# A change to a kernel

A Trainium2 kernel in raw Bass. Each change is traced through the code before it is run; then its result is given, and at the end why.

## The inputs

From the reference program:

~~~python
kernel_name = 'mk_adj_ffn_d2_adj_r2_2b304d'
~~~

The reference program's inputs, by name, type and shape:

~~~text
x: float32 [8192, 128]
adj: int32 [8192, 8192]
L0_gnn_W: float32 [128, 128]
L0_gnn_a: float32 [256, 1]
L0_ffn_W_gat: float32 [128, 16]
L0_ffn_att_src: float32 [4, 4]
L0_ffn_att_dst: float32 [4, 4]
L0_ffn_b_gat: float32 [16]
L0_ffn_ln_gamma: float32 [16]
L0_ffn_ln_beta: float32 [16]
L0_ffn_W1: float32 [4, 128, 256]
L0_ffn_b1: float32 [4, 256]
L0_ffn_W2: float32 [4, 256, 128]
L0_ffn_b2: float32 [4, 128]
L0_ffn_edge_index: int32 [2, 524288]
L1_gnn_W1: float32 [128, 128]
L1_gnn_b1: float32 [128]
L1_gnn_W2: float32 [128, 128]
L1_gnn_Ww: float32 [1, 128]
L1_gnn_bw: float32 [1]
L1_ffn_router_w: float32 [8, 128]
L1_ffn_w1: float32 [8, 341, 128]
L1_ffn_w2: float32 [8, 128, 341]
L1_ffn_w3: float32 [8, 341, 128]
~~~

## The kernel

This version passes the check below. Parts that the changes do not touch are left out, as marked.

~~~python
import math
from contextlib import ExitStack
import concourse.bass as bass
from concourse import mybir
ALU = mybir.AluOpType
ACT = mybir.ActivationFunctionType
AX = mybir.AxisListType
F32 = mybir.dt.float32
BF16 = mybir.dt.bfloat16
I32 = mybir.dt.int32
U16 = mybir.dt.uint16
U8 = mybir.dt.uint8
FP8 = mybir.dt.float8e4
P = 128
BANK = 512
EPS = 1e-5
# ... lines 17 to 23 left out
class Chain:
    def __init__(self, eng, sem):
        self.eng, self.sem, self.n = eng, sem, 0
    def __call__(self, ins):
        self.n += 1
        ins.then_inc(self.sem, 1)
        self.eng.wait_ge(self.sem, self.n)
class Phase:
# ... lines 32 to 41 left out
    def sbuf(self, name, shape, dtype=F32):
        return self.stack.enter_context(self.nc.sbuf_tensor(f"{self.tag}_{name}", shape, dtype))
    def psum(self, name, shape, dtype=F32):
        return self.stack.enter_context(self.nc.psum_tensor(f"{self.tag}_{name}", shape, dtype))
    def sem(self, name):
        sem = self.nc.alloc_semaphore(f"{self.tag}_{name}")
        self.taken.append(sem.num)
# ... lines 49 to 55 stand in the diff
    step(nc.vector.tensor_scalar(mean, mean, 1.0 / width, None, ALU.mult))
    step(nc.vector.tensor_tensor(Y[:], X[:], mean.unsqueeze(2).to_broadcast([P, T, width]), ALU.subtract))
    step(nc.vector.tensor_tensor(work, Y[:], Y[:], ALU.mult))
    step(nc.vector.tensor_reduce(var, work, AX.X, ALU.add))
    step(nc.vector.tensor_scalar(var, var, 1.0 / width, EPS, ALU.mult, ALU.add))
    nc.vector.tensor_copy(rstd, var).then_inc(rsqrt_ready, 1)
# ... lines 62 to 67 stand in the diff
        with nc.Block() as block:
            @block.gpsimd
            def _(pool):
# ... lines 71 to 75 left out
def project_l0(nc, ident, x, W, a, H, WD, work, srow, scol, dcol, low, levels):
    N, D = x.shape
    T = N // P
    G = T // 4
    with Phase(nc, "pj0") as ph:
        X = ph.sbuf("X", [P, T, D])
        XT = ph.sbuf("XT", [P, T, D])
        Wt = ph.sbuf("W", [P, D])
        WT = ph.sbuf("WT", [P, D])
# ... lines 85 to 91 stand in the diff
        ones = ph.sbuf("ones", [2, P])
# ... lines 93 to 100 stand in the diff
        with nc.Block() as block:
            @block.sync
            def _(sp):
                sp.dma_start(Wt[:], W).then_inc(w_in, 16)
                sp.dma_start(Wlast[:], W[D - 1:D, :].to_broadcast([P, D])).then_inc(last_in, 16)
                for s in range(2):
# ... lines 107 to 113 stand in the diff
                dve.wait_ge(last_in, 16)
# ... lines 115 to 130 stand in the diff
                step(nc.vector.tensor_copy(scol[:], both[:, :, 0]))
                dve.sem_inc(scol_ok, 1)
                step(nc.vector.tensor_copy(dcol[:], both[:, :, 1]))
# ... lines 134 to 145 left out
                step(nc.vector.tensor_scalar(lev[:], lev[:], 1.0, 1.0 / REACH, ALU.add, ALU.mult))
                step(nc.vector.tensor_scalar(lev[:], lev[:], 1.0, float(MOST_LEVELS), ALU.add, ALU.min))
                step(nc.vector.tensor_copy(levels[:], lev[:]))
# ... lines 149 to 155 stand in the diff
                act.dma_start(srow[0:N, :].rearrange("(t p) o -> t (p o)", p=P), srows[:]).then_inc(s_out, 16)
                act.dma_start(srow[N:, :].rearrange("(t p) o -> t (p o)", p=P), srows[0:4, :]).then_inc(s_out, 16)
                act.wait_ge(s_out, 32)
            @block.tensor
            def _(pe):
                pe.wait_ge(w_in, 48)
# ... lines 162 to 179 stand in the diff
                nc.tensor.transpose(PS[0:2, 7, 0:P], ext[:], ident[:]).then_inc(ext_turned, 1)
                pe.wait_ge(diag_ok, 1)
                nc.tensor.matmul(PS[:, 7, P:P + 2], ones[:], diag[:], start=True, stop=True).then_inc(all_ok, 1)
def project_edges(nc, ident, x, X, W_gat, att_src, att_dst, XT, tab):
    N, D = x.shape
    T = N // P
    G = T // 4
    HE = W_gat.shape[1]
    NH, NE = att_src.shape
    with Phase(nc, "pj1") as ph:
        Y = ph.sbuf("Y", [P, T, D])
        E = ph.sbuf("E", [P, T, D])
        Wg = ph.sbuf("Wg", [P, HE])
# ... lines 193 to 199 stand in the diff
        xt_ok, xt_out, h_ok, tab_ok, tab_out = ph.sems("xt_ok", "xt_out", "h_ok", "tab_ok", "tab_out")
        with nc.Block() as block:
            @block.sync
            def _(sp):
                sp.dma_start(Y[:], x.rearrange("(t p) d -> p t d", p=P)).then_inc(x_in, 16)
                sp.dma_start(Wg[:], W_gat).then_inc(w_in, 16)
                for k, v in enumerate((att_src, att_dst)):
                    sp.dma_start(att[:, k, :], v.rearrange("(o h) e -> o (h e)", o=1).to_broadcast([P, HE])).then_inc(w_in, 16)
# ... lines 208 to 211 left out
            def _(dve):
                step = Chain(dve, dve_step)
                nc.vector.tensor_scalar(E[:], X[:], 0.0, None, ALU.min).then_inc(neg_ok, 1)
                dve.wait_ge(x_in, 16)
# ... lines 216 to 227 stand in the diff
                dve.wait_ge(w_in, 48)
                for k in range(2):
                    step(nc.vector.tensor_tensor(prod[:], hrow.rearrange("p (t c) -> p t c", t=T),
                                                 att[:, k, :].unsqueeze(1).to_broadcast([P, T, HE]), ALU.mult))
                    step(nc.vector.tensor_reduce(rows[:, :, HE + k * NH:HE + (k + 1) * NH],
                                                 prod[:].rearrange("p t (h e) -> p t h e", h=NH), AX.X, ALU.add))
                dve.sem_inc(tab_ok, 1)
            @block.scalar
            def _(act):
# ... lines 237 to 261 stand in the diff
                        ins = nc.tensor.transpose(PS[:, g % 2, k * P:(k + 1) * P], Y[:, 4 * g + k, :], ident[:])
                    ins.then_inc(xt_ok, 1)
                    if g:
                        turned(g - 1)
                        project(g - 1)
                turned(G - 1)
                project(G - 1).then_inc(h_ok, 1)
def split_rows(nc, step, pos, rows_per, inv_rows, neg_rows, gap, q_int, rest, flip, q_out, idx_out):
    step(nc.vector.tensor_scalar(q_int, pos, inv_rows, None, ALU.mult))
    step(nc.vector.scalar_tensor_tensor(out=rest, in0=q_int, scalar=neg_rows, in1=pos, op0=ALU.mult, op1=ALU.add))
    step(nc.vector.scalar_tensor_tensor(out=flip, in0=rest, scalar=0.0, in1=q_int, op0=ALU.is_lt, op1=ALU.subtract))
    step(nc.vector.scalar_tensor_tensor(out=q_out, in0=rest, scalar=rows_per, in1=flip, op0=ALU.is_ge, op1=ALU.subtract))
    return nc.vector.scalar_tensor_tensor(out=idx_out, in0=q_out, scalar=gap, in1=pos, op0=ALU.mult, op1=ALU.add)
def sort_edges(nc, ident, edge_index, N, rec, plan, self_idx, self_rec, ctl, endi, cont, repeat, runs):
    E = edge_index.shape[1]
    CE = E // P
# ... lines 278 to 285 left out
    with Phase(nc, "sort") as ph:
# ... lines 287 to 293 left out
        before = ph.sbuf("before", [P, P])
# ... lines 295 to 300 left out
        with Phase(nc, "pack") as pk:
# ... lines 302 to 312 left out
            e_in, made, z_ok, step_p, dve_step, cnt_ok, tot_ok, fill_ok, fill_out = pk.sems(
# ... lines 314 to 457 left out
        with Phase(nc, "count") as pc:
# ... lines 459 to 469 left out
            hot, counted, hist_ok, tot_ok, base_ok, dve_step, zero_ok = pc.sems(
                "hot", "counted", "hist_ok", "tot_ok", "base_ok", "dve_step", "zero_ok")
            same_hot, same_counted, same_ok = pc.sems("same_hot", "same_counted", "same_ok")
            runs_clear, runs_out = pc.sems("runs_clear", "runs_out")
            clear = pc.sbuf("clear", [P, CHUNK, runs.shape[1]])
            HC = CE // 2
            with nc.Block() as block:
# ... lines 477 to 480 left out
                def _(sp):
                    rows = runs.rearrange("(p t) c -> p t c", p=P)
                    sp.wait_ge(runs_clear, 1)
                    with sp.Fori(0, LMAX // CHUNK) as i:
                        sp.dma_start(rows[:, bass.ds(i * CHUNK, CHUNK), :], clear[:]).then_inc(runs_out, 16)
# ... lines 486 to 542 left out
        with Phase(nc, "place") as pp:
# ... lines 544 to 560 left out
            hot, ttd, optd, ddd, hcopy, hupd, looked, placed, dve_step, id_ok = pp.sems(
# ... lines 562 to 668 left out
        pool.indirect_dma_start(rec, bass.IndirectOffsetOnAxis(ap=self_idx[:, f:f + 1], axis=0),
                                self_rec[:, f, :], None).then_inc(scat[f], 16)
# ... lines 671 to 701 left out
    T = score.shape[1]
# ... lines 703 to 714 left out
def gate_nodes(nc, ident, rec, tab, runs, ctl, endi, cont, repeat, b_gat, ln_gamma, ln_beta, gates, XT, W1, b1, W2, b2, y, YB, y_in):
    N, TW = tab.shape
    NE = gates.shape[1]
    HE = b_gat.shape[0]
    NH = HE // NE
    NF = N // P
    S = NH + HE
# ... lines 722 to 728 left out
    D, HID = W1.shape[1], W1.shape[2]
# ... lines 730 to 736 left out
    with Phase(nc, "gat") as ph:
# ... lines 738 to 740 left out
        after = ph.sbuf("after", [P, 2], I32)
        with Phase(nc, "runs") as pr:
# ... lines 743 to 758 left out
            first_in, after_in, after_ok, firsti_ok, rc_read, dve_step, ex_ok, exp_ok, run_ok, packed = pr.sems(
# ... lines 760 to 777 left out
            w_in, b2_clear, b2_in, b2_ok, h_ok, hid_ok, y_ok, y_used = pr.sems(
# ... lines 779 to 782 left out
            with nc.Block() as block:
# ... lines 784 to 823 left out
                def _(dve):
# ... lines 825 to 857 left out
                    with dve.Fori(0, pairs) as i:
                        step = LoopSteps(dve, dve_step, START + i * (2 * STEPS))
                        now = step.now
                        for b in range(2):
# ... lines 862 to 885 left out
                            dve.wait_ge(exp_ok, k + 1)
# ... lines 887 to 896 left out
                def _(act):
# ... lines 898 to 903 left out
                    def decays(k):
# ... lines 905 to 907 left out
                        nc.scalar.activation(decay[:, NH:S, 1:C1].rearrange("p (h e) c -> p h e c", h=NH),
                                             ex[:, 1].unsqueeze(2).to_broadcast([P, NH, NE, CK]), ACT.Exp).then_inc(exp_ok, 1)
                    def pack(i, b, k):
                        act.wait_ge(run_ok, k + 3)
                        act.wait_ge(rn_out[b], i * 16 + 16)
                        nc.scalar.copy(RN[b][:], RW[b][:, :, 1:C1].rearrange("p w c -> p c w")).then_inc(packed, 1)
                        act.wait_ge(packed, k + 3)
                        act.sem_inc(passed, 1)
                        act.dma_start(nv[:, bass.ds(k * CK, CK), :], RN[b][:]).then_inc(rn_out[b], 16)
                    def hidden(g, e):
                        for k in range(K):
                            act.wait_ge(h_ok, g * (NE * K) + e * K + k + 1)
                            nc.scalar.activation(HH[e % 2][k][:], HP[:, e % 2 * K + k, :], ACT.Gelu, bias=b1col[:, e, k:k + 1]).then_inc(hid_ok, 1)
                    def leave(g, e):
                        u, x = g * NE + e, (e - 1) % NE
                        act.wait_ge(y_ok, u + 1)
                        act.wait_ge(y_out[x], g * 16 + 16)
                        nc.scalar.copy(YS[x][:], YP[:, x % 2, :]).then_inc(y_used, 1)
# ... lines 926 to 928 left out
                    act.wait_ge(w_in, 16 * (1 + K + NE * K))
# ... lines 930 to 947 left out
                def _(pe):
                    def hidden(g, e):
                        for k in range(K):
# ... lines 951 to 953 left out
                            nc.tensor.matmul(HP[:, e % 2 * K + k, :], up[:, e, k * P:(k + 1) * P], XT[:, bass.ds(g * GQ, GQ), :],
                                             start=True, stop=True).then_inc(h_ok, 1)
                    def output(g, e):
# ... lines 957 to 965 left out
                        ins.then_inc(y_ok, 1)
                    pe.wait_ge(b2_ok, 1)
                    pe.sem_inc(y_ok, 1)
                    pe.wait_ge(w_in, 16 * (1 + K + NE * K))
# ... lines 970 to 980 left out
        with Phase(nc, "carry") as pc:
# ... lines 982 to 997 left out
            dve_step, ends_ok, turned_ok, ex_ok, exp_ok, handed_ok, back_ok, spread_ok, placed, run_in, counted = pc.sems(
                "dve_step", "ends_ok", "turned_ok", "ex_ok", "exp_ok", "handed_ok", "back_ok", "spread_ok", "placed", "run_in", "counted")
            with nc.Block() as block:
                @block.vector
                def _(dve):
# ... lines 1003 to 1028 left out
                    dve.wait_ge(exp_ok, 1)
# ... lines 1030 to 1036 left out
                def _(act):
                    act.wait_ge(ex_ok, 1)
                    nc.scalar.activation(ex[:], ex[:], ACT.Exp).then_inc(exp_ok, 1)
# ... lines 1040 to 1060 left out
                def _(pool):
                    nc.gpsimd.iota(count[:], pattern=[[1, P]], base=0, channel_multiplier=0,
                                   allow_small_or_imprecise_dtypes=True).then_inc(counted, 1)
                    for f in range(NF):
                        pool.indirect_dma_start(RE[:, f, :], None, runs, bass.IndirectOffsetOnAxis(ap=endi[:, f:f + 1], axis=0)).then_inc(run_in, 16)
                    pool.wait_ge(run_in, 16 * NF)
        with Phase(nc, "node") as pn:
# ... lines 1068 to 1075 left out
            agg = pn.sbuf("agg", [P, NF, HE])
            tmp = pn.sbuf("tmp", [P, NF, HE])
            small = pn.sbuf("small", [P, 3, NF])
# ... lines 1079 to 1084 left out
            same_in = pn.sem("same_in")
            par_in, dve_step, ex_ok, exp_ok, var_ok, sqrt_ok, top_ok, top_exp, gates_ok, gates_out = pn.sems(
                "par_in", "dve_step", "ex_ok", "exp_ok", "var_ok", "sqrt_ok", "top_ok", "top_exp", "gates_ok", "gates_out")
            with nc.Block() as block:
                @block.sync
                def _(sp):
                    for k, v in enumerate((b_gat, ln_gamma, ln_beta)):
                        sp.dma_start(par[:, k, :], v.rearrange("(o c) -> o c", o=1).to_broadcast([P, HE])).then_inc(par_in, 16)
                    sp.dma_start(lastrow[:], tab[N - 1:N, :].to_broadcast([P, TW])).then_inc(same_in, 16)
                    sp.dma_start(owna[:], tab.rearrange("(p f) c -> p f c", p=P)[:, :, HE + NH:TW]).then_inc(same_in, 16)
# ... lines 1095 to 1098 left out
                def _(dve):
# ... lines 1100 to 1104 left out
                    def row(k):
# ... lines 1106 to 1110 left out
                    step(nc.vector.tensor_tensor(owna[:], owna[:], lastrow[:, HE:HE + NH].unsqueeze(1).to_broadcast([P, NF, NH]), ALU.add))
# ... lines 1112 to 1115 left out
                    step(nc.vector.tensor_tensor(ex[:, 2], vl[:], mm[:], ALU.subtract))
                    step(nc.vector.tensor_tensor(ex[:, 0], RE[:, :, 0:NH], mm[:], ALU.subtract))
                    step(nc.vector.tensor_tensor(ex[:, 1], cm[:], mm[:], ALU.subtract))
                    dve.sem_inc(ex_ok, 1)
                    dve.wait_ge(exp_ok, 1)
# ... lines 1121 to 1126 left out
                    step(nc.vector.reciprocal(sm[:], sm[:]))
                    step(nc.vector.tensor_tensor(heads(agg[:]), heads(RE[:, :, 2 * NH:W]), over(ex[:, 0]), ALU.mult))
                    step(nc.vector.tensor_tensor(heads(tmp[:]), CE[:, S + NH:2 * S, :].rearrange("p (h e) f -> p f h e", h=NH), over(ex[:, 1]), ALU.mult))
                    step(nc.vector.tensor_tensor(agg[:], agg[:], tmp[:], ALU.add))
                    step(nc.vector.tensor_tensor(heads(tmp[:]), over(vl[:]), heads(lastrow[:, 0:HE].unsqueeze(1).to_broadcast([P, NF, HE])), ALU.mult))
                    step(nc.vector.tensor_tensor(agg[:], agg[:], tmp[:], ALU.add))
# ... lines 1133 to 1139 stand in the diff
                    step(nc.vector.tensor_scalar(sc[:], sc[:], 1.0 / NH, None, ALU.mult))
                    top_two(nc, step, sc[:], left[:], [sel[0][:], sel[1][:]], best, free[:])
                    nc.vector.tensor_tensor(g2[:, 1, :], best[:, 1, :], best[:, 0, :], ALU.subtract).then_inc(top_ok, 1)
                    dve.wait_ge(top_exp, 1)
                    step(nc.vector.tensor_scalar(g2[:, 0, :], g2[:, 1, :], 1.0, None, ALU.add))
                    step(nc.vector.reciprocal(g2[:, 0, :], g2[:, 0, :]))
# ... lines 1146 to 1150 left out
                def _(act):
                    act.wait_ge(ex_ok, 1)
                    nc.scalar.activation(ex[:], ex[:], ACT.Exp).then_inc(exp_ok, 1)
                    act.wait_ge(var_ok, 1)
                    nc.scalar.activation(small[:, 1, :], small[:, 2, :], ACT.Sqrt).then_inc(sqrt_ok, 1)
# ... lines 1156 to 1158 left out
class LoopSteps:
    def __init__(self, eng, sem, base=0):
        self.eng, self.sem, self.base, self.n = eng, sem, base, 0
    def __call__(self, ins):
        self.n += 1
        ins.then_inc(self.sem, 1)
        return self.base + self.n
    def now(self, ins):
        self.eng.wait_ge(self.sem, self(ins))
def attend_leaky(nc, adj, adjT, H, WD, srow, scol, dcol, low, levels, prop, ident, beside):
    D = prop.shape[2]
    T = prop.shape[1] - 4
    N = T * P
    D1 = D + 1
    RT = 4
    R = RT * P
# ... lines 1175 to 1192 left out
    with Phase(nc, "at0") as ph:
# ... lines 1194 to 1206 left out
        todo = ph.sbuf("todo", [P, T + RT])
        agg = ph.sbuf("agg", [P, R])
        res = ph.sbuf("res", [P, RT, D1])
        st = ph.sbuf("st", [P, 3, RT])
        mean = ph.sbuf("mean", [P, D])
# ... lines 1212 to 1216 left out
        start_ok, sum_ok, sum_out, mean_ok, mean_out, dve_step, passed = ph.sems(
            "start_ok", "sum_ok", "sum_out", "mean_ok", "mean_out", "dve_step", "passed")
        turned, relud, made, mult, agg_out, projected, res_out, ev_ok, exp_ok, q_ok, q_out = ph.sems(
            "turned", "relud", "made", "mult", "agg_out", "projected", "res_out", "ev_ok", "exp_ok", "q_ok", "q_out")
        h_ok, low_ok, s_in = ph.sems("h_ok", "low_ok", "s_in")
        copied = [ph.sem("copied_act"), ph.sem("copied_dve")]
        in_b = [ph.sem(f"in{b}") for b in range(NBUF)]
        stored = [ph.sem(f"stored{b}") for b in range(NAT)]
# ... lines 1225 to 1237 left out
        with nc.Block() as block:
# ... lines 1239 to 1242 left out
            def _(sp):
                def row(i):
# ... lines 1245 to 1250 left out
                def body(l, i, following):
# ... lines 1252 to 1255 left out
                    sp.dma_start(qs[:], row(i + 1)).then_inc(s_in, 16)
# ... lines 1257 to 1261 left out
                with sp.Fori(0, n) as l:
                    sp.wait_ge(q_ok, l * (NB + 1) + 1)
                    sp.sem_inc(passed, 1)
                    sp.dma_start(qs[:], row(0)).then_inc(s_in, 16)
# ... lines 1266 to 1269 left out
            def _(act):
                def level_start(l):
                    act.wait_ge(ev_ok, l + 1)
                    nc.scalar.activation(flat[:], flat[:], ACT.Exp, scale=0.01)
                    nc.scalar.activation(steep[:], ev[:], ACT.Exp, scale=0.99).then_inc(exp_ok, 1)
# ... lines 1275 to 1284 left out
                def copy(q, v):
                    c = v // VC
                    act.wait_ge(stored[c % NAT], q * (16 * C // NAT) + 16 * (c // NAT) + 16)
                    act.wait_ge(turned, q * V + v + 1 + NBUF * VC)
                    nc.scalar.copy(AT[c % NAT][:, 2 * (v % VC):2 * (v % VC) + 2, :], TP[v % 2][:]).then_inc(copied[0], 1)
# ... lines 1290 to 1293 left out
                def lift(q, e):
                    act.wait_ge(mult, q * V + NBUF)
                    act.wait_ge(projected, e + 1)
                    nc.scalar.copy(agg[:], OUT[:]).then_inc(agg_out, 1)
# ... lines 1298 to 1319 left out
            def _(dve):
                def level_start(l):
# ... lines 1322 to 1329 left out
                    dve.wait_ge(exp_ok, l + 1)
                    step.now(nc.vector.tensor_tensor(H[:], H[:], flat[:].unsqueeze(2).to_broadcast([P, T, D]), ALU.mult))
                    dve.sem_inc(h_ok, 1)
# ... lines 1333 to 1348 left out
                def copy(q, v):
                    c = v // VC
                    dve.wait_ge(stored[c % NAT], q * (16 * C // NAT) + 16 * (c // NAT) + 16)
                    dve.wait_ge(turned, q * V + v + 1 + NBUF * VC)
                    nc.vector.tensor_copy(AT[c % NAT][:, 2 * (v % VC):2 * (v % VC) + 2, :], TP[v % 2][:]).then_inc(copied[1], 1)
# ... lines 1354 to 1377 left out
                def level_end(l):
                    step = LoopSteps(dve, dve_step, START + AT_LEVEL + l * (AT_LEVEL + (NB + 1) * IN_BODY) + NB * IN_BODY)
                    finish(step, l * (NB + 1) + NB, slice(T, T + RT))
# ... lines 1381 to 1386 left out
                nc.vector.memset(enough[:, 0:RT], 0.0)
# ... lines 1388 to 1392 left out
                step(nc.vector.memset(todo[:], 1.0))
                step.now(nc.vector.memset(prop[:], 0.0))
                dve.wait_ge(sum_ok, 1)
                nc.vector.tensor_scalar(agg[:, 0:P], OUT[:, 0:P], 1.0 / N, None, ALU.mult).then_inc(sum_out, 1)
                dve.wait_ge(mean_ok, 1)
                nc.vector.tensor_copy(mean[:], RES[:, 0, 0, 0:D]).then_inc(mean_out, 1)
# ... lines 1399 to 1407 stand in the diff
                    c = v // VC
                    if v % VC == 0:
                        pe.wait_ge(in_b[c % NBUF], q * (64 * C // NBUF) + 64 * (c // NBUF) + 64)
                    x = copier((v - 2) % V)
                    pe.wait_ge(copied[x], q * PER_BLOCK[x] + (copies(v - 2)[x] if v >= 2 else copies(V + v - 2)[x] - PER_BLOCK[x]) + 1)
                def turn(v):
                    c = v // VC
                    for k in range(2):
                        for t in range(RT):
# ... lines 1417 to 1419 left out
                def multiply(q, e, v):
# ... lines 1421 to 1423 left out
                    for k in range(2):
                        u = 2 * v + k
                        ins = nc.tensor.matmul(OUT[:], H[:, u, :], PT[v % NBUF][:, k, :], start=(u == 0), stop=(u == T - 1))
                    ins.then_inc(mult, 1)
                def project(e):
                    pe.wait_ge(agg_out, e + 1)
                    pe.wait_ge(res_out, e + 1)
                    for t in range(RT):
                        ins = nc.tensor.matmul(RES[:, t // 2, t % 2, 0:D1], agg[:, t * P:(t + 1) * P], WD[:], start=True, stop=True)
# ... lines 1433 to 1444 left out
                for k in range(T):
                    ins = nc.tensor.matmul(OUT[:, 0:P], H[:, k, :], one[:], start=(k == 0), stop=(k == T - 1))
                ins.then_inc(sum_ok, 1)
                pe.wait_ge(sum_out, 1)
                nc.tensor.matmul(RES[:, 0, 0, 0:D], agg[:, 0:P], WD[:, 0:D], start=True, stop=True).then_inc(mean_ok, 1)
# ... lines 1450 to 1458 left out
                nested(pe, lambda l: (pe.wait_ge(h_ok, l + 1), pe.sem_inc(passed, 1)), body, lambda l: project(l * (NB + 1) + NB))
def project_l1(nc, X, H, work, row_w, dcol, low, levels, ident, W1, b1, W2, Ww, bw):
    T, D = X.shape[1], X.shape[2]
    G = T // 4
    HID = W1.shape[0]
    with Phase(nc, "pj2") as ph:
        FT = [ph.sbuf(f"FT{k}", [P, 4, D]) for k in range(2)]
        W = ph.sbuf("W", [HID, 2, D])
        wcol = ph.sbuf("wcol", [HID, 1])
# ... lines 1468 to 1474 stand in the diff
        diag = ph.sbuf("diag", [3, 3])
        ones = ph.sbuf("ones", [3, P])
        lev = ph.sbuf("lev", [1, 1])
        PS = ph.psum("ps", [P, 5, BANK])
        w_in, rep_ok, c_ok, c_out, var_ok, sqrt_ok, dve_step, h_ok, t_ok, t_out, d_ok = ph.sems(
            "w_in", "rep_ok", "c_ok", "c_out", "var_ok", "sqrt_ok", "dve_step", "h_ok", "t_ok", "t_out", "d_ok")
        ext_ok, turned_ok, diag_ok, all_ok, u_ok = ph.sems("ext_ok", "turned_ok", "diag_ok", "all_ok", "u_ok")
        with nc.Block() as block:
            @block.sync
            def _(sp):
                sp.dma_start(wcol[:], Ww.rearrange("o h -> h o")).then_inc(w_in, 16)
                sp.dma_start(W[:, 0, :], W1).then_inc(w_in, 16)
                sp.dma_start(W[:, 1, :], W2).then_inc(w_in, 16)
                sp.dma_start(bias[:, 0:1], b1.rearrange("(h o) -> h o", o=1)).then_inc(w_in, 16)
                sp.dma_start(bias[:, 1:2], bw.rearrange("(o c) -> o c", o=1).to_broadcast([P, 1])).then_inc(w_in, 16)
            @block.vector
            def _(dve):
                step = Chain(dve, dve_step)
                dve.wait_ge(w_in, 80)
                nc.vector.tensor_copy(wrep[:], wcol[:].to_broadcast([HID, P])).then_inc(rep_ok, 1)
# ... lines 1495 to 1507 stand in the diff
                step(nc.vector.tensor_scalar(scol[:], both[:, :, 0], bias[:, 2:3], None, ALU.add))
                step(nc.vector.tensor_copy(dcol[:], both[:, :, 1]))
# ... lines 1510 to 1525 left out
                step(nc.vector.tensor_scalar(row_w[:], scol[:], ext[:, 2:3], -LEVEL, ALU.subtract, ALU.max))
                dve.sem_inc(u_ok, 1)
# ... lines 1528 to 1534 stand in the diff
            def _(pe):
                pe.wait_ge(rep_ok, 1)
                for k in range(2):
# ... lines 1538 to 1546 stand in the diff
                            ins = nc.tensor.transpose(PS[:, g % 2, k * P:(k + 1) * P], H[:, 4 * g + k, :], ident[:])
                        ins.then_inc(t_ok, 1)
                    if g:
                        m = g - 1
                        pe.wait_ge(t_out, m + 1)
                        for t in range(4 * m, 4 * m + 4):
                            ins = nc.tensor.matmul(PS[:, 2, 2 * t:2 * t + 2], FT[m % 2][:, t % 4, :], c12[:], start=True, stop=True)
                        ins.then_inc(d_ok, 1)
# ... lines 1555 to 1558 left out
def attend_levels(nc, adjT, X, F, row_w, dcol, low, levels, ident):
    T, D = F.shape[1], F.shape[2]
# ... lines 1561 to 1570 left out
    with Phase(nc, "at1") as ph:
# ... lines 1572 to 1575 left out
        todo = ph.sbuf("todo", [P, T])
# ... lines 1577 to 1580 left out
        used, fin, dve_step, ev_ok, exp_ok, left_ok, part_ok, split_ok, passed = ph.sems(
            "used", "fin", "dve_step", "ev_ok", "exp_ok", "left_ok", "part_ok", "split_ok", "passed")
        in_b = [ph.sem(f"in{b}") for b in range(NBUF)]
# ... lines 1584 to 1593 left out
        with nc.Block() as block:
# ... lines 1595 to 1626 left out
            def _(act):
                def level_start(l):
                    act.wait_ge(ev_ok, l + 1)
                    nc.scalar.activation(ev[:], ev[:], ACT.Exp).then_inc(exp_ok, 1)
# ... lines 1631 to 1638 left out
            def _(dve):
                def level_start(l):
# ... lines 1641 to 1644 left out
                    dve.wait_ge(exp_ok, l + 1)
# ... lines 1646 to 1657 left out
                def finish(step, i, q, g, x):
# ... lines 1659 to 1670 left out
                    row = X[:, t, :].rearrange("p a d -> p (a d)")
# ... lines 1672 to 1685 left out
def route_l1(nc, ident, X, router_w, w1, w2, w3, up, gate, down, slots, tiles):
    T, D = X.shape[1], X.shape[2]
# ... lines 1688 to 1693 left out
    NJ = tiles.shape[2]
# ... lines 1695 to 1697 left out
    with Phase(nc, "rt") as ph:
        Y = ph.sbuf("Y", [P, T, D + 2])
        FT = [ph.sbuf(f"FT{b}", [P, 4, D]) for b in range(2)]
# ... lines 1701 to 1704 left out
        st6 = ph.sbuf("st6", [P, T, 6])
        small = ph.sbuf("small", [P, 4, T])
# ... lines 1707 to 1732 left out
        row = ph.sbuf("row", [1, 4, NJ])
        PS = ph.psum("ps", [P, 7, BANK])
        w_in, var_ok, sqrt_ok, dve_step, y_ok, t_ok, t_out, l_ok, ex_ok, exp_ok = ph.sems(
            "w_in", "var_ok", "sqrt_ok", "dve_step", "y_ok", "t_ok", "t_out", "l_ok", "ex_ok", "exp_ok")
        r_ok, r_out, turned, up_out, gate_out, down_out = ph.sems("r_ok", "r_out", "turned", "up_out", "gate_out", "down_out")
        made, pool_step, both_ok, rank_ok, dest_ok, again_ok, count_ok, zeroed = ph.sems(
            "made", "pool_step", "both_ok", "rank_ok", "dest_ok", "again_ok", "count_ok", "zeroed")
        scat = [[ph.sem(f"scat{k}_{s}") for s in range(NQ)] for k in range(2)]
        n_w = 2 + 2 * K
        with nc.Block() as block:
            @block.sync
            def _(sp):
                sp.dma_start(rw[:], router_w).then_inc(w_in, 16)
                for dst, w in ((W13[0], w1), (W13[1], w3)):
                    for k, (o, n) in enumerate(parts):
                        sp.dma_start(dst[0:n, :, k, :], w[:, o:o + n, :].rearrange("e h c -> h e c")).then_inc(w_in, 16)
                sp.dma_start(W2[:], w2.rearrange("e c h -> c e h")).then_inc(w_in, 16)
# ... lines 1750 to 1752 left out
                for e in range(NE):
                    n = sp.value_load(cnti[0:1, 0, e:e + 1], min_val=0, max_val=N)
                    sp.dma_start(slots[bass.ds(n + e * REGION, BANK), :].rearrange("(p q) c -> p q c", q=4), zero[:]).then_inc(zeroed, 16)
                sp.wait_ge(zeroed, 16 * (NE + 1))
            @block.gpsimd
            def _(pool):
# ... lines 1759 to 1774 left out
                def scatter(k, s):
                    for t in range(QT):
                        pool.indirect_dma_start(slots, bass.IndirectOffsetOnAxis(ap=dest[:, s, k, t:t + 1], axis=0),
                                                Y[:, s * QT + t, :], None).then_inc(scat[k][s], 16)
# ... lines 1779 to 1789 left out
            def _(pe):
# ... lines 1791 to 1801 left out
                def logits(s):
                    for h in range(GQ + 1):
                        g = s * GQ + h
                        if h < GQ:
                            pe.wait_ge(y_ok, g + 1)
                            if g >= 2:
                                pe.wait_ge(t_out, g - 1)
                            for k in range(4):
                                ins = nc.tensor.transpose(PS[:, g % 2, k * P:(k + 1) * P], Y[:, 4 * g + k, 0:D], ident[:])
                            ins.then_inc(t_ok, 1)
                        if h:
                            pe.wait_ge(t_out, g)
# ... lines 1814 to 1817 left out
                pe.wait_ge(w_in, 16 * n_w)
# ... lines 1819 to 1830 left out
            def _(act):
                act.wait_ge(r_ok, 1)
                nc.scalar.copy(rwT[:], PS[:, 6, 0:NE]).then_inc(r_out, 1)
                act.wait_ge(var_ok, 1)
                nc.scalar.activation(small[:, 2, :], small[:, 1, :], ACT.Sqrt).then_inc(sqrt_ok, 1)
                for s in range(NQ):
                    for g in range(s * GQ, (s + 1) * GQ):
                        act.wait_ge(t_ok, g + 1)
                        if g >= 2:
                            act.wait_ge(l_ok, g // GQ)
                        nc.scalar.copy(FT[g % 2][:], PS[:, g % 2, :].rearrange("p (t d) -> p t d", d=D)).then_inc(t_out, 1)
                    act.wait_ge(ex_ok, s + 1)
                    nc.scalar.activation(prob[:], prob[:], ACT.Exp).then_inc(exp_ok, 1)
# ... lines 1844 to 1851 left out
            def _(dve):
# ... lines 1853 to 1926 left out
                mean, var, rstd, odd = (small[:, k, :] for k in range(4))
# ... lines 1928 to 1952 left out
def experts(nc, tag, X, XT, G, hidden, up, down, gate=None, b1=None, b2=None, gates=None, out=None):
    T, D = X.shape[1], X.shape[2]
# ... lines 1955 to 1961 left out
    with Phase(nc, tag) as ph:
# ... lines 1963 to 1969 left out
        in_ok, one_ok, h_ok, silu_ok, hid_ok, y_ok, y_used, x_out = ph.sems(
# ... lines 1971 to 2067 left out
def experts_routed(nc, ident, X, F, hidden, weights, slots, tiles, y, out):
    T, D = X.shape[1], X.shape[2]
# ... lines 2070 to 2081 left out
    with Phase(nc, "ex1") as ph:
# ... lines 2083 to 2094 left out
        turned, xs_ok, h_ok, silu_ok, hid_ok, y_ok, ys_ok, meta_ok, passed, x_out = ph.sems(
# ... lines 2096 to 2101 left out
        with nc.Block() as block:
# ... lines 2103 to 2186 left out
            def _(act):
# ... lines 2188 to 2191 left out
                def copy(j, b):
                    act.wait_ge(turned, j + 1)
                    nc.scalar.copy(XS[b][:], TP[:]).then_inc(xs_ok, 1)
# ... lines 2195 to 2250 left out
def combine_l0(nc, X, gates, y, YB, y_in):
    T, D = X.shape[1], X.shape[2]
# ... lines 2253 to 2257 left out
    with Phase(nc, "cmb") as ph:
        G = ph.sbuf("G", [P, T, NE])
# ... lines 2260 to 2282 left out
def graph_network(nc, x, adj, L0_gnn_W, L0_gnn_a, L0_ffn_W_gat, L0_ffn_att_src, L0_ffn_att_dst, L0_ffn_b_gat,
# ... lines 2284 to 2286 left out
    N, D = x.shape
    T = N // P
    NE0, NE1 = L0_ffn_W1.shape[0], L1_ffn_w1.shape[0]
    HID1 = L1_ffn_w1.shape[1]
    NH, HE = L0_ffn_att_src.shape[0], L0_ffn_b_gat.shape[0]
    CHUNK = 32
    LMAX = (-(-(L0_ffn_edge_index.shape[1] + N) // (P * CHUNK)) + 1) * CHUNK
    def dram(name, shape, dtype=F32):
# ... lines 2295 to 2306 left out
    with Phase(nc, "top") as top:
# ... lines 2308 to 2317 left out
        X = wide[:, 4:, :]
        with Phase(nc, "g0") as ph:
            H = ph.sbuf("H", [P, T, D])
# ... lines 2321 to 2326 left out
            attend_leaky(nc, adj, adjT, H, WD, srow, scol, dcol, low, levels, wide, ident,
                         beside=lambda pool, at: scatter_records(nc, pool, at, rec, plan, self_idx, self_rec, ctl))
        with Phase(nc, "f0") as ph:
            XT = ph.sbuf("XT", [P, T, D])
# ... lines 2331 to 2368 left out
~~~

## The check

Each version is built for the chip and then run in the instruction-level simulator with its race detector on. The run must end, and the outputs must be finite and agree with the reference within bounds. A version can fail by a data race, a semaphore race, a deadlock, NaN or inf, wrong values, a read of memory that it has not written, or a refusal by the build. The simulator fills memory that was never written with NaN and refuses most reads of bytes that still belong to an earlier tile.

## Change 1, to the kernel above

~~~diff
--- before.py
+++ after.py
@@ -49,7 +49,7 @@
         return sem
     def sems(self, *names):
         return [self.sem(n) for n in names]
-def norm_rows(nc, dve, step, X, Y, work, small, rsqrt_ready, sqrt_done, width):
+def norm_whole(nc, dve, step, X, Y, work, small, rsqrt_ready, sqrt_done, width):
     T = X.shape[1]
     mean, var, rstd = small[:, 0, :], small[:, 1, :], small[:, 2, :]
     step(nc.vector.tensor_reduce(mean, X[:], AX.X, ALU.add))
@@ -62,6 +62,28 @@
     dve.wait_ge(sqrt_done, 1)
     step(nc.vector.reciprocal(rstd, var))
     step(nc.vector.tensor_tensor(Y[:], Y[:], rstd.unsqueeze(2).to_broadcast([P, T, width]), ALU.mult))
+def norm_rows(nc, dve, step, X, Y, st6, small, rsqrt_ready, sqrt_done, width, rows_ok, beside=None):
+    T = X.shape[1]
+    mean, var, rstd, odd = (small[:, k, :] for k in range(4))
+    for t in range(T):
+        if beside is not None:
+            beside(t)
+        ins = nc.vector.bn_stats(st6[:, t, :], X[:, t, :])
+    step(ins)
+    step(nc.vector.tensor_tensor(odd, st6[:, :, 1], st6[:, :, 4], ALU.subtract))
+    step(nc.vector.tensor_tensor(odd, odd, odd, ALU.mult))
+    step(nc.vector.tensor_tensor(var, st6[:, :, 2], st6[:, :, 5], ALU.add))
+    step(nc.vector.scalar_tensor_tensor(out=var, in0=odd, scalar=width / 4.0, in1=var, op0=ALU.mult, op1=ALU.add))
+    step(nc.vector.tensor_scalar(var, var, 1.0 / width, EPS, ALU.mult, ALU.add))
+    dve.sem_inc(rsqrt_ready, 1)
+    step(nc.vector.tensor_tensor(mean, st6[:, :, 1], st6[:, :, 4], ALU.add))
+    step(nc.vector.tensor_scalar(mean, mean, 0.5, None, ALU.mult))
+    dve.wait_ge(sqrt_done, 1)
+    step(nc.vector.reciprocal(rstd, rstd))
+    for t in range(T):
+        ins = nc.vector.tensor_scalar(Y[:, t, :], X[:, t, :], mean[:, t:t + 1], rstd[:, t:t + 1], ALU.subtract, ALU.mult)
+        if t % 4 == 3:
+            ins.then_inc(rows_ok, 1)
 def make_identity(nc, ident):
     with Phase(nc, "id") as ph:
         zeroed, made = ph.sems("zeroed", "made")
@@ -85,7 +107,8 @@
         a2 = ph.sbuf("a2", [P, 2])
         wa = ph.sbuf("wa", [P, 2])
         srows = ph.sbuf("srows", [T, P])
-        small = ph.sbuf("small", [P, 3, T])
+        small = ph.sbuf("small", [P, 4, T])
+        st6 = ph.sbuf("st6", [P, T, 6])
         ext = ph.sbuf("ext", [P, 2])
         ext2 = ph.sbuf("ext2", [2, 1])
         diag = ph.sbuf("diag", [2, 2])
@@ -93,8 +116,9 @@
         lev = ph.sbuf("lev", [1, 1])
         ext_ok, ext_turned, diag_ok, all_ok = ph.sems("ext_ok", "ext_turned", "diag_ok", "all_ok")
         PS = ph.psum("ps", [P, 8, BANK])
-        x_in, w_in, var_ok, sqrt_ok, dve_step, xn_ok, wt_ok, wt_out, wa_ok, wa_out = ph.sems(
-            "x_in", "w_in", "var_ok", "sqrt_ok", "dve_step", "xn_ok", "wt_ok", "wt_out", "wa_ok", "wa_out")
+        w_in, var_ok, sqrt_ok, dve_step, xn_ok, wt_ok, wt_out, wa_ok, wa_out = ph.sems(
+            "w_in", "var_ok", "sqrt_ok", "dve_step", "xn_ok", "wt_ok", "wt_out", "wa_ok", "wa_out")
+        x_in = [ph.sem(f"x_in{q}") for q in range(4)]
         xt_ok, xt_out, d_ok, last_in = ph.sems("xt_ok", "xt_out", "d_ok", "last_in")
         scol_ok, s_turned, s_rows, s_out = ph.sems("scol_ok", "s_turned", "s_rows", "s_out")
         Wlast = ph.sbuf("Wlast", [P, D])
@@ -107,7 +131,7 @@
                     sp.dma_start(a2[:, s:s + 1], a[s * D:(s + 1) * D, :]).then_inc(w_in, 16)
                 xv = x.rearrange("(t p) d -> p t d", p=P)
                 for q in range(4):
-                    sp.dma_start(X[:, q * T // 4:(q + 1) * T // 4, :], xv[:, q * T // 4:(q + 1) * T // 4, :]).then_inc(x_in, 16)
+                    sp.dma_start(X[:, q * T // 4:(q + 1) * T // 4, :], xv[:, q * T // 4:(q + 1) * T // 4, :]).then_inc(x_in[q], 16)
             @block.vector
             def _(dve):
                 step = Chain(dve, dve_step)
@@ -115,16 +139,13 @@
                 dve.wait_ge(w_in, 48)
                 step(nc.vector.tensor_tensor(WD[:, 0:D], Wt[:], Wlast[:], ALU.subtract))
                 step(nc.vector.tensor_copy(WD[:, D:D + 1], ident[:, D - 1:D]))
-                dve.wait_ge(x_in, 64)
-                norm_rows(nc, dve, step, X, H, work, small, var_ok, sqrt_ok, D)
-                nc.vector.tensor_copy(small[:, 2, 0:1], small[:, 1, 0:1]).then_inc(xn_ok, 1)
                 dve.wait_ge(wt_ok, 1)
                 nc.vector.tensor_copy(WT[:], PS[:, 7, 0:D]).then_inc(wt_out, 1)
                 dve.wait_ge(wa_ok, 1)
                 nc.vector.tensor_copy(wa[:], PS[:, 7, 128:130]).then_inc(wa_out, 1)
-                for g in range(G):
-                    dve.wait_ge(xt_ok, g + 1)
-                    nc.vector.tensor_copy(XT[:, 4 * g:4 * g + 4, :], PS[:, g % 2, :].rearrange("p (t d) -> p t d", t=4)).then_inc(xt_out, 1)
+                norm_rows(nc, dve, step, X, H, st6, small, var_ok, sqrt_ok, D, xn_ok,
+                          beside=lambda t: dve.wait_ge(x_in[t // (T // 4)], 16) if t % (T // 4) == 0 else None)
+                dve.wait_ge(xt_ok, G)
                 step(nc.vector.memset(H[:, :, D - 1], 1.0))
                 dve.wait_ge(d_ok, G)
                 both = PS[:, 6, 0:2 * T].rearrange("p (t k) -> p t k", k=2)
@@ -149,7 +170,10 @@
             @block.scalar
             def _(act):
                 act.wait_ge(var_ok, 1)
-                nc.scalar.activation(small[:, 1, :], small[:, 2, :], ACT.Sqrt).then_inc(sqrt_ok, 1)
+                nc.scalar.activation(small[:, 2, :], small[:, 1, :], ACT.Sqrt).then_inc(sqrt_ok, 1)
+                for g in range(G):
+                    act.wait_ge(xt_ok, g + 1)
+                    nc.scalar.copy(XT[:, 4 * g:4 * g + 4, :], PS[:, g % 2, :].rearrange("p (t d) -> p t d", t=4)).then_inc(xt_out, 1)
                 act.wait_ge(s_turned, 1)
                 nc.scalar.copy(srows[:], PS[0:T, 5, 0:P]).then_inc(s_rows, 1)
                 act.wait_ge(s_rows, 1)
@@ -162,18 +186,22 @@
                 nc.tensor.transpose(PS[:, 7, 0:D], Wt[:], ident[:]).then_inc(wt_ok, 1)
                 pe.wait_ge(wt_out, 1)
                 nc.tensor.matmul(PS[:, 7, 128:130], WT[:], a2[:], start=True, stop=True).then_inc(wa_ok, 1)
-                pe.wait_ge(xn_ok, 1)
                 pe.wait_ge(wa_out, 1)
+                def scores(g):
+                    pe.wait_ge(xt_out, g + 1)
+                    for k in range(4):
+                        ins = nc.tensor.matmul(PS[:, 6, 2 * (4 * g + k):2 * (4 * g + k) + 2], XT[:, 4 * g + k, :], wa[:], start=True, stop=True)
+                    ins.then_inc(d_ok, 1)
                 for g in range(G):
+                    pe.wait_ge(xn_ok, g + 1)
                     if g >= 2:
                         pe.wait_ge(xt_out, g - 1)
                     for k in range(4):
                         ins = nc.tensor.transpose(PS[:, g % 2, k * P:(k + 1) * P], H[:, 4 * g + k, :], ident[:])
                     ins.then_inc(xt_ok, 1)
-                    pe.wait_ge(xt_out, g + 1)
-                    for k in range(4):
-                        ins = nc.tensor.matmul(PS[:, 6, 2 * (4 * g + k):2 * (4 * g + k) + 2], XT[:, 4 * g + k, :], wa[:], start=True, stop=True)
-                    ins.then_inc(d_ok, 1)
+                    if g:
+                        scores(g - 1)
+                scores(G - 1)
                 pe.wait_ge(scol_ok, 1)
                 nc.tensor.transpose(PS[0:T, 5, 0:P], scol[:], ident[:]).then_inc(s_turned, 1)
                 pe.wait_ge(ext_ok, 1)
@@ -193,7 +221,8 @@
         att = ph.sbuf("att", [P, 2, HE])
         rows = ph.sbuf("rows", [P, T, HE + 2 * NH])
         prod = ph.sbuf("prod", [P, T, HE])
-        small = ph.sbuf("small", [P, 3, T])
+        small = ph.sbuf("small", [P, 4, T])
+        st6 = ph.sbuf("st6", [P, T, 6])
         PS = ph.psum("ps", [P, 4, BANK])
         x_in, w_in, neg_ok, exp_ok, var_ok, sqrt_ok, dve_step, y_ok = ph.sems(
             "x_in", "w_in", "neg_ok", "exp_ok", "var_ok", "sqrt_ok", "dve_step", "y_ok")
@@ -216,12 +245,7 @@
                 step(nc.vector.scalar_tensor_tensor(out=X[:], in0=X[:], scalar=0.0, in1=Y[:], op0=ALU.max, op1=ALU.add))
                 dve.wait_ge(exp_ok, 1)
                 step(nc.vector.scalar_tensor_tensor(out=X[:], in0=E[:], scalar=-1.0, in1=X[:], op0=ALU.add, op1=ALU.add))
-                norm_rows(nc, dve, step, X, Y, E[:], small, var_ok, sqrt_ok, D)
-                dve.sem_inc(y_ok, 1)
-                for g in range(G):
-                    if g % 2:
-                        dve.wait_ge(xt_ok, g + 1)
-                        nc.vector.tensor_copy(XT[:, 4 * g:4 * g + 4, :], PS[:, g % 2, :].rearrange("p (t d) -> p t d", t=4)).then_inc(xt_out, 1)
+                norm_rows(nc, dve, step, X, Y, st6, small, var_ok, sqrt_ok, D, y_ok)
                 dve.wait_ge(h_ok, 1)
                 hrow = PS[:, 2:4, :].rearrange("p b c -> p (b c)")
                 nc.vector.tensor_copy(rows[:, :, 0:HE], hrow.rearrange("p (t c) -> p t c", t=T))
@@ -237,25 +261,22 @@
                 act.wait_ge(neg_ok, 1)
                 nc.scalar.activation(E[:], E[:], ACT.Exp).then_inc(exp_ok, 1)
                 act.wait_ge(var_ok, 1)
-                nc.scalar.activation(small[:, 1, :], small[:, 2, :], ACT.Sqrt).then_inc(sqrt_ok, 1)
-                for g in range(0, G, 2):
+                nc.scalar.activation(small[:, 2, :], small[:, 1, :], ACT.Sqrt).then_inc(sqrt_ok, 1)
+                for g in range(G):
                     act.wait_ge(xt_ok, g + 1)
-                    nc.scalar.copy(XT[:, 4 * g:4 * g + 4, :], PS[:, g % 2, :].rearrange("p (t d) -> p t d", t=4)).then_inc(exp_ok, 1)
+                    nc.scalar.copy(XT[:, 4 * g:4 * g + 4, :], PS[:, g % 2, :].rearrange("p (t d) -> p t d", t=4)).then_inc(xt_out, 1)
             @block.tensor
             def _(pe):
-                pe.wait_ge(y_ok, 1)
                 pe.wait_ge(w_in, 48)
                 def turned(g):
-                    if g % 2:
-                        pe.wait_ge(xt_out, g // 2 + 1)
-                    else:
-                        pe.wait_ge(exp_ok, g // 2 + 2)
+                    pe.wait_ge(xt_out, g + 1)
                 def project(g):
                     for t in range(4 * g, 4 * g + 4):
                         o = t * HE
                         ins = nc.tensor.matmul(PS[:, 2 + o // BANK, o % BANK:o % BANK + HE], XT[:, t, :], Wg[:], start=True, stop=True)
                     return ins
                 for g in range(G):
+                    pe.wait_ge(y_ok, g + 1)
                     if g >= 2:
                         turned(g - 2)
                     for k in range(4):
@@ -1133,7 +1154,7 @@
                     step(nc.vector.tensor_tensor(heads(agg[:]), heads(agg[:]), over(sm[:]), ALU.mult))
                     dve.wait_ge(par_in, 48)
                     step(nc.vector.tensor_tensor(agg[:], agg[:], row(0), ALU.add))
-                    norm_rows(nc, dve, step, agg, agg, tmp[:], small, var_ok, sqrt_ok, HE)
+                    norm_whole(nc, dve, step, agg, agg, tmp[:], small, var_ok, sqrt_ok, HE)
                     step(nc.vector.tensor_tensor(agg[:], agg[:], row(1), ALU.mult))
                     step(nc.vector.tensor_tensor(agg[:], agg[:], row(2), ALU.add))
                     step(nc.vector.tensor_reduce(sc[:], agg[:].rearrange("p f (h e) -> p f e h", h=NH), AX.X, ALU.add))
@@ -1399,9 +1420,8 @@
                 copy(0, 0)
                 copy(0, 1)
                 n = nested(dve, level_start, body, level_end)
-                with dve.Fori(0, T) as t:
-                    row = prop[:, bass.ds(t + RT, 1), :].rearrange("p a d -> p (a d)")
-                    nc.vector.scalar_tensor_tensor(out=row, in0=mean[:], scalar=todo[:, bass.ds(t + RT, 1)], in1=row, op0=ALU.mult, op1=ALU.add)
+                for t in range(T):
+                    ins = nc.vector.scalar_tensor_tensor(out=prop[:, t + RT, :], in0=mean[:], scalar=todo[:, t + RT:t + RT + 1], in1=prop[:, t + RT, :], op0=ALU.mult, op1=ALU.add)
             @block.tensor
             def _(pe):
                 def room(q, v):
@@ -1468,7 +1488,8 @@
         wrep = ph.sbuf("wrep", [HID, P])
         bias = ph.sbuf("bias", [P, 3])
         c12 = ph.sbuf("c12", [D, 2])
-        small = ph.sbuf("small", [P, 3, T])
+        small = ph.sbuf("small", [P, 4, T])
+        st6 = ph.sbuf("st6", [P, T, 6])
         scol = ph.sbuf("scol", [P, T])
         ext = ph.sbuf("ext", [P, 3])
         ext3 = ph.sbuf("ext3", [3, 1])
@@ -1495,13 +1516,8 @@
                 dve.wait_ge(c_ok, 1)
                 nc.vector.tensor_tensor(bias[:, 2:3], PS[:, 3, 2:3], bias[:, 1:2], ALU.add)
                 nc.vector.tensor_copy(c12[:], PS[:, 3, 0:2]).then_inc(c_out, 1)
-                norm_rows(nc, dve, step, X, H, work, small, var_ok, sqrt_ok, D)
-                dve.sem_inc(h_ok, 1)
+                norm_rows(nc, dve, step, X, H, st6, small, var_ok, sqrt_ok, D, h_ok)
                 for g in range(G):
-                    dve.wait_ge(t_ok, g + 1)
-                    if g >= 2:
-                        dve.wait_ge(d_ok, g - 1)
-                    nc.vector.tensor_copy(FT[g % 2][:], PS[:, g % 2, :].rearrange("p (t d) -> p t d", d=D)).then_inc(t_out, 1)
                     nc.vector.tensor_tensor(X[:, 4 * g:4 * g + 4, :], X[:, 4 * g:4 * g + 4, :], H[:, 4 * g:4 * g + 4, :], ALU.add)
                 dve.wait_ge(d_ok, G)
                 both = PS[:, 2, 0:2 * T].rearrange("p (t k) -> p t k", k=2)
@@ -1528,7 +1544,12 @@
             @block.scalar
             def _(act):
                 act.wait_ge(var_ok, 1)
-                nc.scalar.activation(small[:, 1, :], small[:, 2, :], ACT.Sqrt).then_inc(sqrt_ok, 1)
+                nc.scalar.activation(small[:, 2, :], small[:, 1, :], ACT.Sqrt).then_inc(sqrt_ok, 1)
+                for g in range(G):
+                    act.wait_ge(t_ok, g + 1)
+                    if g >= 2:
+                        act.wait_ge(d_ok, g - 1)
+                    nc.scalar.copy(FT[g % 2][:], PS[:, g % 2, :].rearrange("p (t d) -> p t d", d=D)).then_inc(t_out, 1)
                 act.wait_ge(u_ok, 1)
                 nc.scalar.activation(row_w[:], row_w[:], ACT.Exp)
             @block.tensor
@@ -1538,9 +1559,9 @@
                     nc.tensor.matmul(PS[:, 3, k:k + 1], W[:, k, :], wcol[:], start=True, stop=True)
                 nc.tensor.matmul(PS[:, 3, 2:3], wrep[:], bias[:, 0:1], start=True, stop=True).then_inc(c_ok, 1)
                 pe.wait_ge(c_out, 1)
-                pe.wait_ge(h_ok, 1)
                 for g in range(G + 1):
                     if g < G:
+                        pe.wait_ge(h_ok, g + 1)
                         if g >= 2:
                             pe.wait_ge(t_out, g - 1)
                         for k in range(4):
~~~

### Trace

1. Hunks in order.
 - `norm_rows` becomes `norm_whole`. A new `norm_rows` uses `st6`, four rows of `small`, `rows_ok` and `beside`.
 - `project_l0`: `small` [P,4,T], `st6` [P,T,6], four `x_in` semaphores; DVE order changed; XT copies move to ACT; PE is pipelined through `scores`. Banks 0, 1, 5, 6, 7.
 - `project_edges`: same buffers; all XT copies on ACT with `xt_out`; PE waits on `y_ok` per group.
 - `gate_nodes`: calls `norm_whole`.
 - `attend_leaky`: the last Fori over T becomes a Python loop.
 - `project_l1`: same buffers; FT copies move to ACT; `h_ok` per group; the DVE adds `X += H` stay without `t_ok`.

2. Arithmetic of the new norm. `bn_stats` fills six values per tile; columns 1 and 4 are used as half means, 2 and 5 as half sums of squares. With n = width/2 per half, the total is M2a + M2b + d²·n/2 = M2a + M2b + d²·width/4. The code has `scalar=width / 4.0`, then `1.0 / width, EPS`. The mean is half the sum. The formula holds if the columns mean that; the Trainium skill does not state the layout. The passing `route_l1` declares the same `st6` [P,T,6] and `small` [P,4,T], and its Sqrt goes from `small[:, 1, :]` to `small[:, 2, :]`.

3. Are all `st6` tiles complete at the first read? Only the last `bn_stats` goes through `step`. The VectorE queue is strict FIFO per the Trainium skill's PSUM page, and the increment fires on completion of the last one, so tiles 0..T-1 are behind that wait. Then every op is stepped up to `dve.sem_inc(rsqrt_ready, 1)`. ACT reads var (row 1) and writes rstd (row 2); DVE meanwhile writes mean (row 0). Rows are disjoint. `dve.wait_ge(sqrt_done, 1)` precedes the stepped reciprocal. All three changed ACT lines use row 1 to row 2; `norm_whole` keeps rstd = row 2, output row 1, matching the untouched node line.

4. What does the tail of `norm_rows` leave open? The old body ended in a stepped multiply. The new tail issues T `tensor_scalar` ops; each fourth has `ins.then_inc(rows_ok, 1)`, and DVE waits on none. Each caller that then reads or overwrites Y on DVE needs its own wait. This is carried into steps 5, 6 and 7.

5. `project_l0`. T = 4G. `beside` waits on `x_in[t // (T // 4)]` at t = 0, G, 2G, 3G, and load q fills tiles qG..(q+1)G-1 and gives its own semaphore 16. PE: after `w_in` 48 it gives `wt_ok`, waits `wt_out`, gives `wa_ok`, waits `wa_out`; DVE does the matching copies before the norm, so no cycle arises.
 - Trip 0: `xn_ok`≥1, bank 0, `xt_ok`=1.
 - Trip 1: `xn_ok`≥2, bank 1, then `scores(0)` at `xt_out`≥1.
 - Trip 2: `xt_out`≥1 before bank 0 is rewritten, which is ACT's copy of group 0.
 - Last: `scores(G-1)` at `xt_out`≥G; `d_ok` reaches G.

 ACT reads bank g%2 while PE writes the other bank or bank 6. The H question: `step(nc.vector.memset(H[:, :, D - 1], 1.0))` overwrites what `tensor_scalar` wrote and PE reads. `dve.wait_ge(xt_ok, G)` stands in front; PE's last transpose was after `xn_ok`≥G, so both hazards are ordered.

6. `project_edges`. X's last update is stepped before `bn_stats` reads it. Y's raw x was consumed by a stepped op. PE: `w_in` 48, then `y_ok`≥g+1 per trip; `turned(g - 2)` is `xt_out`≥g-1, right for bank reuse; `turned(g-1)` is `xt_out`≥g before `project(g-1)`. At the end `turned(G - 1)` needs G increments, and ACT gives G. `exp_ok` now has only the Exp increment; DVE waits for 1. DVE's next act is `dve.wait_ge(h_ok, 1)`, and it reads bank 2 and 3 after all projects. No printed DVE line reads Y after the norm.

7. `project_l1`. Hand-off counts first: ACT at g waits `t_ok`≥g+1 and, for g≥2, `d_ok`≥g-1, which PE gives in trip g-1; PE in trip g waits `t_out`≥g-1. For g = 0, 1, 2 and G-1 each needed increment precedes its waiter, so no cycle.

 Now DVE after the norm: the next instruction is
 `nc.vector.tensor_tensor(X[:, 4 * g:4 * g + 4, :], X[:, ...], H[:, 4 * g:4 * g + 4, :], ALU.add)`.
 H tiles 4g..4g+3 were just written by `tensor_scalar(Y[:, t, :], ...)`, on the same engine. Is there a wait between? The old code had two: the stepped multiply, and `dve.wait_ge(t_ok, g + 1)`, which came after `h_ok`. Both are removed. The last DVE wait is that of the stepped reciprocal, before any H write. `h_ok` is waited on by PE alone; `dve.wait_ge(d_ok, G)` follows the adds.

8. Does FIFO order close it? The Trainium skill's VectorE page says the drain does not make a same-engine read after write safe, and that a semaphore or one intervening DVE op removed the stale read it measured. For g = 0, T-4 other tile ops lie between; for g = G-1, tiles T-4..T-1 are followed by G-1 adds. So stale values are unlikely on silicon when G > 1. The detector judges ordering, not luck of distance. The code puts a wait even where time has passed: `LoopSteps.__call__` returns a count, which lets a later wait name an earlier step, and every other printed DVE read after write stands behind one. No printed passing line leaves such a read unwaited. The pair therefore stands unordered. The write of X after the norm's read of X is write after read on the same queue, also with no wait between.

9. Remaining places. `attend_leaky`: each unrolled row reads `mean`, `todo` and its own `prop` row with in-place output; the same accesses as the Fori's, with no reader between rows. The waits closing `nested` are left out. Growth of SBUF is 4T + 24T bytes, small; the totals cannot be formed. Operands are legal: ACT reads PSUM fp32 into SBUF; `mean[:, t:t + 1]` and `rstd[:, t:t + 1]` are [P,1] fp32 scalars.

10. Weighing. The semaphore counts and banks hold in all three projections, so no hang or bank conflict is expected. An open pair is in `project_l1`: unwaited `tensor_scalar` writes of H and the DVE adds that read it. It is present on every schedule, and the values would likely still be right, so the detector is forecast to report it first. The doubt is whether it counts separated ops on one queue as ordered.

Verdict before the run: it fails with a data race (chance of passing: 35 in 100).

### Result

The version failed with a data race.

~~~text
RaceCondition: Single-core race (core 0)
READ(top_F) without proper synchronization with prior op WRITE(top_F) which is DVE instruction #3755, but this READ is only synchronized with DVE instructions through #3754.
Prior Instruction I-6316 : DVE TensorScalarPtr wait:S[pj2_dve_step]>=9 out=[dt.float32@top_F_set:[[8192, 128], [1, 128]]] in=[dt.float32@top_X_set+512:[[8704, 128], [1, 128]], dt.float32@pj2_small_set:[[256, 128], [1, 1]], dt.float32@pj2_small_set+128:[[256, 128], [1, 1]]] op0=AluOpType.subtract reverse0=False op1=AluOpType.mult reverse1=False apply_transpose=False is_tensor_scalar_addr=False is_scalar_tensor_tensor=False is_tensor_tensor_scan=False negate_second_output=False 
Current Instruction I-6380 : DVE TensorTensor out=[dt.float32@top_X_set+512:[[8704, 128], [1, 512]]] in=[dt.float32@top_X_set+512:[[8704, 128], [1, 512]], dt.float32@top_F_set:[[8192, 128], [1, 512]]] op=AluOpType.add 
~~~

## Trying a fix

Step 7 found it: I-6316 is the tile 0 `tensor_scalar` of `norm_rows`, #3755, and I-6380 the g = 0 add reading `top_F`, here `H`. The last DVE wait, `pj2_dve_step` at 9, covers only #3754. `h_ok` already counts the writes, so DVE must wait for it.

~~~diff
--- before.py
+++ after.py
@@ -1518,4 +1518,5 @@
                 nc.vector.tensor_copy(c12[:], PS[:, 3, 0:2]).then_inc(c_out, 1)
                 norm_rows(nc, dve, step, X, H, st6, small, var_ok, sqrt_ok, D, h_ok)
+                dve.wait_ge(h_ok, G)
                 for g in range(G):
                     nc.vector.tensor_tensor(X[:, 4 * g:4 * g + 4, :], X[:, 4 * g:4 * g + 4, :], H[:, 4 * g:4 * g + 4, :], ALU.add)
~~~

DVE itself gives `h_ok` G increments, the last on tile T-1, so `dve.wait_ge(h_ok, G)` covers every write of `H` before the first add. These increments need nothing from PE or ACT after `sqrt_ok`, so no cycle arises. PE's waits on `h_ok` are untouched, and no count changes. The message lies in `pj2`, after `pj0`, `at0` and `pj1`. What remains is a hidden fault later in `pj2` or beyond it, which seems unlikely. Chance of passing: 91 in 100.

The patched version passed the check.

The run confirms that `dve.wait_ge(h_ok, G)` orders every write of `H` before the adds; the patched version was not run on a chip. It cures the fault and keeps the change. It also orders the first adds after the last write of `H`, which they do not read. "DVE must wait for it" is too strong: a stepped last write, with its `rows_ok` increment given by `dve.sem_inc` after it, would also order the reads; that was not tried. The check reported no other fault in the patched version.

## Why change 1 failed

The deciding rule comes from the message: a DVE read needs a wait or an explicit drain that covers an earlier DVE write of the bytes it reads, even on one queue. Before the change the stepped final multiply covered `H`, and `dve.wait_ge(t_ok, g + 1)` stood before each add.

The Trainium skill's VectorE page says that the drain does not make such a read safe, but that one intervening DVE op removed the measured stale read. Other DVE ops lie between each write of `H` and its add here, so by that measurement stale values are unlikely on a chip; the fault shown is the checker's report of a missing order, and no version was run on a chip.

The trace in hindsight. The forecast was right. Steps 7 and 8 decided it: the missing wait after the stepped reciprocal, and the refusal to let distance on the queue stand in for one. With T = 64 and G = 16, 60 tile ops lie between tile 3 and the first add, and 15 adds follow tile 63 before the last add, as step 8's T-4 and G-1 say. The doubt in step 10, whether the checker counts separated ops on one queue as ordered, is settled: it does not. The pass of the patched version bears out, in the simulator, the layout guess of step 2 and the hand-offs of steps 5 to 7. Step 9 rested partly on left-out lines around `nested`.

To carry over. When a helper's last stepped write is replaced by a loop that signals only another engine, look in each caller for a same-engine read of that output and for a wait covering it, however many ops lie between.
